# A change to a kernel

A Trainium2 kernel in raw Bass. Each change is traced through the code before it is run; then its result is given, and at the end why.

## The inputs

From the reference program:

~~~python
kernel_name = 'mk_xattn_ffn_d1_seqx_r4_8e1ab7'
~~~

The reference program's inputs, by name, type and shape:

~~~text
x: float32 [64, 256, 256]
ctx_1024: float32 [64, 120, 256]
L0_xattn_Wq: float32 [256, 256]
L0_xattn_bq: float32 [256]
L0_xattn_Wk: float32 [256, 256]
L0_xattn_bk: float32 [256]
L0_xattn_Wv: float32 [256, 256]
L0_xattn_bv: float32 [256]
L0_xattn_ln_gamma: float32 [256]
L0_xattn_ln_beta: float32 [256]
L0_ffn_gate_w: float32 [16, 256]
L0_ffn_expert_w: float32 [16, 256, 256]
L0_ffn_expert_b: float32 [16, 256]
~~~

## The kernel

This version passes the check below. Parts that the changes do not touch are left out, as marked.

~~~python
from contextlib import ExitStack
import concourse.bass as bass
from concourse import mybir
F32 = mybir.dt.float32
F32R = mybir.dt.float32r
BF16 = mybir.dt.bfloat16
I32 = mybir.dt.int32
U32 = mybir.dt.uint32
ALU = mybir.AluOpType
ACT = mybir.ActivationFunctionType
AX_X = mybir.AxisListType.X
P = 128
NB, S, D = 64, 256, 256
SC = 120
NH = 16
E = 16
NT = S // P
KC = D // P
TOK = NB * S
SCALE = (D // NH) ** -0.5
EPS = 1e-5
ROW = D + 4
W_COL, TO_COL, RSTD_COL, NMR_COL = D, D + 1, D + 2, D + 3
H2_COL = ROW
PAD = P
REGION = TOK + 2 * PAD
TILES = TOK // P + E
SPARE = E // 2 * REGION
ROWS = SPARE + E * P
PAD_ID = TOK
OUT_ROWS = TOK + 2 * E * P
PART_ROWS = ROWS + 2 * E * P
U = 8
LEAD, LOOPS = 12, (NB - 4 - 12) // U
V = 16
PAIRS = V // 2
TRIPS = TILES // V
WE_PIECES = 8
LOG_EXP_SET = 6
class Batch:
    def __init__(self, i, c):
        self.i, self.c = i, c
    def __sub__(self, n):
        return Batch(self.i, self.c - n)
    def __add__(self, n):
        return Batch(self.i, self.c + n)
    def exists(self, low=0):
        return self.i is not None or low <= self.c < NB
    def times(self, k, plus=0):
        n = k * self.c + plus
        return n if self.i is None else self.i * (k * U) + n
    def uses(self, bufs, k):
        n = k * (self.c // bufs + 1)
        return n if self.i is None else self.i * (k * U // bufs) + n
    def buf(self, bufs):
        return self.c % bufs
def settle(eng, passed):
    eng.sem_inc(passed, 1)
def dense_steps(eng, step, low, high):
    for s in range(low, LEAD):
        step(Batch(None, s))
    with eng.Fori(0, LOOPS) as i:
        for j in range(U):
            step(Batch(i, LEAD + j))
    for s in range(LEAD + LOOPS * U, high):
        step(Batch(None, s))
def expert_bodies(eng, body, k, peel_first=0, peel_last=0):
    for i in range(peel_first):
        body(k, i)
    with eng.Fori(peel_first, TRIPS - peel_last) as i:
        body(k, i)
    for i in range(TRIPS - peel_last, TRIPS):
        body(k, i)
def pair_number(k, i, j):
    return i * PAIRS + (k * TRIPS * PAIRS + j)
def slot_uses(k, i, j, each, plus=0):
    return i * each + each * (k * TRIPS + j // PAIRS + plus)
def table_reader(nc, eng, table, column, max_val):
    regs = [eng.alloc_register(f"column{column}_{n}") for n in range(V)]
    def read(k, i):
        half = int(isinstance(i, int) and i * V >= P)
        row = (column * 2 + k) * 2 + half
        eng.load(regs, table[row:row + 1, bass.ds(i * V - half * P, V)])
        return [nc.snap(r, min_val=0, max_val=max_val) for r in regs]
    return read
def build(nc, x, ctx_t, wkv_t, wq_t, gate_t, we_t, bkv, be, bq, gamma, beta, out):
    bins = [nc.dram_tensor(f"bins{k}", [ROWS, ROW], F32, kind="Internal").ap() for k in range(2)]
    part = nc.dram_tensor("part", [PART_ROWS, D], F32, kind="Internal").ap()
    bkv_dram = nc.dram_tensor("bkv_dram", [3, 2 * D], BF16, kind="Internal").ap()
    be_dram = nc.dram_tensor("be_dram", [3, E * D], BF16, kind="Internal").ap()
    def parts_as_rows(dram):
        return dram.rearrange("n (p m) -> p n m", p=P)
    with ExitStack() as ctx:
        def sb(name, shape, dt=F32):
            return ctx.enter_context(nc.sbuf_tensor(name, shape, dt))
        def ps(name, shape, dt=F32):
            return ctx.enter_context(nc.psum_tensor(name, shape, dt))
        def sem(name):
            return ctx.enter_context(nc.semaphore(name))
        ident = sb("ident", [P, P])
        ones_row = sb("ones_row", [1, P])
        ones_bf = sb("ones_bf", [P, P], BF16)
        before = sb("before", [P, P], BF16)
        not_before = sb("not_before", [P, P], BF16)
        head_mask = sb("head_mask", [P, KC, P])
        iota_e = sb("iota_e", [P, E])
        id_step = sb("id_step", [P, NT], I32)
        tile_no = sb("tile_no", [P, 2])
        bin_base = sb("bin_base", [P, NT, 2, E])
        eps = sb("eps", [P, 1])
        wkv_head = sb("wkv_head", [P, KC, 2 * D], F32R)
        wkv_rest = sb("wkv_rest", [P, KC, 2 * D], F32R)
        wq = sb("wq", [P, KC, D])
        wg = sb("wg", [P, KC, E])
        we = sb("we", [P, KC, E * D])
        we_head = sb("we_head", [P, KC, E * D], F32R)
        we_rest = we[:].bitcast(F32R)
        bkv_rows = sb("bkv_rows", [P, 2 * D], BF16)
        be_rows = sb("be_rows", [P, E * D], BF16)
# ... lines 120 to 127 left out
        beta_sb = sb("beta_sb", [P, D])
        second_pads = sb("second_pads", [P, E, ROW])
        xh = sb("xh", [P, 2, 4 * NT, D])
        x_sb, h = [xh[:, n].rearrange("p (b t) d -> p b t d", t=NT) for n in range(2)]
        c_sb = sb("c_sb", [P, 4, KC, SC])
        c_head = sb("c_head", [P, 2, KC, SC], F32R)
        c_rest = sb("c_rest", [P, 2, KC, SC], F32R)
        h_t = sb("h_t", [P, KC, NT, P])
        kv = sb("kv", [SC, 2, D])
        q_t = sb("q_t", [P, KC, NT, P])
        kvm = sb("kvm", [P, KC, P])
        att = sb("att", [P, NT, D])
        scaled = sb("scaled", [P, NT, D])
        x_beta = sb("x_beta", [P, 2, NT, D])
        rows = [sb(f"rows{k}", [P, 4, NT, ROW]) for k in range(2)]
        h2_t = sb("h2_t", [P, KC, NT, P])
        st = sb("st", [P, 3, NT, 6])
        mv = sb("mv", [P, 3, 2, NT, 2])
        lnv = sb("lnv", [P, 3, NT])
        rstd = sb("rstd", [P, 2, 2, NT])
        nmr = sb("nmr", [P, NT])
        scores = sb("scores", [P, NT, E])
        top = sb("top", [P, NT, 8])
        top_i = sb("top_i", [P, NT, 8], U32)
        top_f = sb("top_f", [P, NT, 2])
        neg_max = sb("neg_max", [P, NT])
        gap = sb("gap", [P, NT])
# ... lines 155 to 158 left out
        picked = sb("picked", [P, NT * 2, E])
        signed_pos = sb("signed_pos", [P, NT * 2])
        pos = sb("pos", [P, 2, NT, 2], I32)
        ends = sb("ends", [P, 2, E])
        counts = sb("counts", [P, 2, E])
        pad_at = sb("pad_at", [P, 2, E], I32)
        cnt_i = sb("cnt_i", [P, 2, E], I32)
        tiles_i = sb("tiles_i", [P, 2, E], I32)
        tiles_f = sb("tiles_f", [P, 2, E])
        scan = sb("scan", [P, 2, 2, E])
# ... lines 169 to 172 left out
        found = sb("found", [P, 2, 2, 2])
        table = sb("table", [8, P], I32)
        row_in = sb("row_in", [P, V, 2 * ROW])
        wkv = row_in[:].rearrange("p v r -> p (v r)")[:, 4 * D:8 * D].rearrange("p (c n) -> p c n", c=KC)
        put_at = sb("put_at", [P, V], I32)
        row_head = sb("row_head", [P, 2, 2, KC, P], F32R)
        row_rest = sb("row_rest", [P, 2, 2, KC, P], F32R)
# ... lines 180 to 192 left out
        YB = len(ps_y)
        pads = [row_in[:, V // 2:V, :].rearrange("p v r -> p (v r)").rearrange("p (e r) -> p e r", e=E),
                second_pads[:]]
# ... lines 196 to 200 left out
        s_const = sem("pool_constants_made")
# ... lines 202 to 209 left out
        s_init = sem("dram_fill_written")
# ... lines 211 to 222 left out
        s_padfill = sem("pad_row_step")
# ... lines 224 to 257 left out
        s_pad = sem("pad_positions_ready")
        s_padw = [sem(f"pad_rows_written{k}") for k in range(2)]
        s_tab = sem("table_step")
        s_found = sem("table_columns_ready")
        s_tt = sem("table_transposed")
        s_table = sem("table_placed")
        s_in = [sem(f"row_pair_loaded{n}") for n in range(PAIRS)]
        s_rowh = sem("row_pair_normalised")
        s_prt = sem("row_pair_transposed")
        s_rhead = sem("row_heads_ready")
        s_rt = sem("row_pair_copied")
        s_py = sem("pair_multiplied")
        s_y = sem("pair_result_ready")
        s_part = [sem(f"partial_sums_loaded{n}") for n in range(PAIRS)]
        s_sum2 = sem("pair_rows_summed")
        s_put = [sem(f"pair_rows_put{n}") for n in range(PAIRS)]
        x_v = x.rearrange("(n p t) d -> n p t d", p=P, t=NT)
        def batch_of(view, b):
            if b.i is None:
                return view[b.c]
            return view[bass.ds(b.times(1), 1)].rearrange("o p a d -> (o p) a d")
        def pieces(step, each):
            return range(min(step * each, WE_PIECES), min((step + 1) * each, WE_PIECES))
        def piece(n):
            return slice(n * E * D // WE_PIECES, (n + 1) * E * D // WE_PIECES)
        def fill(eng, k, low, high):
            eng.wait_ge(s_pad, 1)
            eng.wait_ge(s_const, 3)
            regs = [eng.alloc_register(f"pad{k}_{e}") for e in range(low, high)]
            eng.load(regs, pad_at[0:1, k, low:high])
            for e, reg in zip(range(low, high), regs):
                at = nc.snap(reg, min_val=0, max_val=SPARE - P)
                eng.dma_start(bins[k][bass.ds(at, P), :], pads[k][:, e, :]).then_inc(s_padw[k], 16)
                if k == 1:
                    eng.dma_start(part[bass.ds(at, P), :], pads[k][:, e, 0:D]).then_inc(s_padw[k], 16)
            for reg in regs:
                eng.free_register(reg)
        block = ctx.enter_context(nc.Block())
        @block.sync
        def _(sp):
            def load(b):
                n = b.buf(4)
                if b.i is not None or b.c >= 4:
                    sp.wait_ge(s_xb, (b - 4).times(1, 1))
                    sp.wait_ge(s_h, (b - 4).times(1, 1))
                    sp.wait_ge(s_crest, (b - 4).times(1, 1))
                sp.dma_start(x_sb[:, n], batch_of(x_v, b)).then_inc(s_x[n], 16)
                sp.dma_start(c_sb[:, n], batch_of(ctx_t, b)).then_inc(s_c[n], 16)
# ... lines 306 to 322 left out
            def prepare_experts(step):
# ... lines 324 to 328 left out
                    sp.wait_ge(s_ebd, 16)
                    sp.dma_start(be_rows[0:65:32, :], be_dram).then_inc(s_eb, 16)
                for n in pieces(step, 4):
                    sp.dma_start(we[:, :, piece(n)],
                                 we_t.rearrange("(c p) n -> p c n", p=P)[:, :, piece(n)]
                                 ).then_inc(s_we[n], 16)
                if step >= LEAD - 8:
                    sp.wait_ge(s_const, 2)
                    q, k = divmod(step - (LEAD - 8), 2)
                    spare = slice(SPARE + 4 * q * P, SPARE + 4 * (q + 1) * P)
                    sp.dma_start(bins[k][spare, :].rearrange("(j p) d -> p j d", p=P),
                                 pads[k][:, 4 * q:4 * q + 4, :]).then_inc(s_init, 16)
                    if k == 1:
                        sp.dma_start(part[spare, :].rearrange("(j p) d -> p j d", p=P),
                                     pads[k][:, 4 * q:4 * q + 4, 0:D]).then_inc(s_init, 16)
            def step(s):
                nxt = s + 4
                if nxt.exists():
                    load(nxt)
                if s.i is None and s.c < LEAD:
                    prepare_experts(s.c)
            dense_steps(sp, step, 0, NB)
            fill(sp, 0, 0, E // 2)
            for n in range(4):
                sp.wait_ge(s_row[n], 64 * (NB // 4))
            sp.wait_ge(s_table, 1)
            first_rows = table_reader(nc, sp, table, 0, ROWS - P)
            def load_partial(j, firsts):
                for t in range(2):
                    sp.dma_start(row_in[:, 2 * j + t, 0:D],
                                 part[bass.ds(firsts[2 * j + t], P), :]).then_inc(s_part[j], 16)
            def load_rows(k, i):
                firsts = first_rows(k, i)
                first_trip = isinstance(i, int) and i == 0
                if first_trip:
                    sp.wait_ge(s_padw[k], (k + 1) * E * 16)
                for j in range(PAIRS):
                    if not (first_trip and k == 0):
                        sp.wait_ge(s_sum2, pair_number(k, i, j) - PAIRS + 1)
                    for t in range(2):
                        sp.dma_start(row_in[:, 2 * j + t, k * ROW:(k + 1) * ROW],
                                     bins[k][bass.ds(firsts[2 * j + t], P), :]).then_inc(s_in[j], 16)
                    if k == 1 and not first_trip:
                        load_partial(j, firsts)
                if first_trip and k == 0:
                    fill(sp, 1, 0, E // 2)
                    fill(sp, 1, E // 2, E)
                if first_trip and k == 1:
                    for j in range(PAIRS):
                        sp.wait_ge(s_put[j], 32 * TRIPS)
                    for j in range(PAIRS):
                        load_partial(j, firsts)
            expert_bodies(sp, load_rows, 0, peel_first=1, peel_last=1)
            expert_bodies(sp, load_rows, 1, peel_first=1, peel_last=1)
            for j in range(PAIRS):
                sp.wait_ge(s_put[j], 2 * 32 * TRIPS)
        @block.gpsimd
        def _(pool):
            steps = [0]
            def done(ins):
                steps[0] += 1
                ins.then_inc(s_step, 1)
                pool.wait_ge(s_step, steps[0])
            done(pool.memset(ident[:], 0.0))
            done(pool.affine_select(out=ident[:], in_=ident[:], compare_op=ALU.not_equal, fill=1.0, base=0,
                                    pattern=[[-1, P]], channel_multiplier=1))
            done(pool.memset(ones_bf[:], 1.0))
            done(pool.memset(ones_row[:], 1.0))
            done(pool.affine_select(out=before[:], in_=ones_bf[:], compare_op=ALU.is_gt, fill=0.0, base=0,
                                    pattern=[[1, P]], channel_multiplier=-1))
            done(pool.affine_select(out=not_before[:], in_=ones_bf[:], compare_op=ALU.is_ge, fill=0.0, base=0,
                                    pattern=[[-1, P]], channel_multiplier=1))
            G = D // NH
            mask = head_mask[:].rearrange("p c (g j) -> p c g j", j=G)
            done(pool.memset(head_mask[:], SCALE))
            done(pool.affine_select(out=mask, in_=mask, compare_op=ALU.is_ge, fill=0.0, base=0,
                                    pattern=[[0, KC], [-G, P // G], [0, G]], channel_multiplier=1))
            done(pool.affine_select(out=mask, in_=mask, compare_op=ALU.is_ge, fill=0.0, base=G - 1,
                                    pattern=[[0, KC], [G, P // G], [0, G]], channel_multiplier=-1))
            done(pool.iota(iota_e[:], [[1, E]], base=0, channel_multiplier=0,
                           allow_small_or_imprecise_dtypes=True))
            done(pool.iota(tile_no[:], [[P, 2]], base=0, channel_multiplier=1,
                           allow_small_or_imprecise_dtypes=True))
            base = bin_base[:].rearrange("p t c (r o) -> p (t c) r o", o=2)
            done(pool.iota(base[:, :, :, 0], [[0, NT * 2], [REGION, E // 2]], base=0, channel_multiplier=0,
                           allow_small_or_imprecise_dtypes=True))
            done(pool.iota(base[:, :, :, 1], [[0, NT * 2], [-REGION, E // 2]], base=1 - REGION,
                           channel_multiplier=0, allow_small_or_imprecise_dtypes=True))
            done(pool.iota(id_step[:], [[0, NT]], base=4 * S, channel_multiplier=0))
            done(pool.memset(rows[1][:, :, :, D:ROW], 0.0))
            ids = rows[1][:].bitcast(I32)[:, :, :, TO_COL]
            pool.iota(ids, [[S, 4], [1, NT]], base=0, channel_multiplier=NT).then_inc(s_const, 1)
            pool.wait_ge(s_w[3], 48)
            def make_pads():
                pool.wait_ge(s_const, 1)
                for k in range(2):
                    i = pool.memset(pads[k], 0.0)
                i.then_inc(s_padfill, 1)
                pool.wait_ge(s_padfill, 1)
                number_pads(E * P)
            def number_pads(first):
                pool.iota(pads[0].bitcast(I32)[:, :, TO_COL], [[P, E]], base=ROWS + first, channel_multiplier=1)
                pool.iota(pads[1].bitcast(I32)[:, :, TO_COL], [[P, E]], base=PAD_ID + first,
                          channel_multiplier=1).then_inc(s_const, 1)
            def context_rest(b):
                pool.wait_ge(s_chead, b.times(1, 1))
                if b.i is not None or b.c >= 2:
                    pool.wait_ge(s_pkv, (b - 2).times(1, 1))
                pool.tensor_tensor(c_rest[:, b.buf(2)], c_sb[:, b.buf(4)],
                                   c_head[:, b.buf(2)].bitcast(F32),
                                   ALU.subtract).then_inc(s_crest, 1)
            context_rest(Batch(None, 0))
            def step(s):
                p = s - 1
                if p.exists():
                    pool.wait_ge(s_x1, p.times(NT, NT))
                if (s + 1).exists():
                    context_rest(s + 1)
                if s.exists():
                    n = s.buf(2)
                    pool.wait_ge(s_x[s.buf(4)], s.uses(4, 16))
                    pool.tensor_tensor(x_beta[:, n], x_sb[:, s.buf(4)],
                                       beta_sb[:].unsqueeze(1).to_broadcast([P, NT, D]),
                                       ALU.add).then_inc(s_xb, 1)
                if s.i is None and s.c == 0:
                    make_pads()
                if s.i is None and s.c >= 1:
                    for n in pieces(s.c - 1, 2):
                        pool.wait_ge(s_whead, n + 1)
                        pool.tensor_tensor(we_rest[:, :, piece(n)], we[:, :, piece(n)],
                                           we_head[:, :, piece(n)].bitcast(F32),
                                           ALU.subtract).then_inc(s_wrest, 1)
                f = s - 3
                if f.exists():
                    r0, r1 = [rows[k][:, f.buf(4)] for k in range(2)]
                    pool.wait_ge(s_w0, f.times(1, 1))
                    pool.tensor_tensor(r1[:, :, W_COL], r0[:, :, W_COL], exp_gap[:], ALU.mult).then_inc(s_w1, 1)
                    if f.i is not None or f.c >= 4:
                        pool.wait_ge(s_row[f.buf(4)], (f - 4).uses(4, 64))
                        ids = r1[:, :, TO_COL].bitcast(I32)
                        pool.tensor_tensor(ids, ids, id_step[:], ALU.add).then_inc(s_id, 1)
                        pool.wait_ge(s_id, (f - 4).times(1, 1))
                    pool.wait_ge(s_w1, f.times(1, 1))
                    pool.wait_ge(s_pos, f.times(1, 1))
                    settle(pool, s_passed[1])
                    for t in range(NT):
                        for k in range(2):
                            pool.indirect_dma_start(
                                out=bins[k], in_=rows[k][:, f.buf(4), t, :],
                                out_offset=bass.IndirectOffsetOnAxis(ap=pos[:, f.buf(2), t, k:k + 1], axis=0),
                                in_offset=None).then_inc(s_row[f.buf(4)], 16)
            dense_steps(pool, step, 0, NB + 3)
            pool.wait_ge(s_init, 16 * 12)
            number_pads(0)
            def put(k, i):
                for j in range(PAIRS):
                    pool.wait_ge(s_sum2, pair_number(k, i, j) + 1)
                    settle(pool, s_passed[1])
                    for t in range(2 * j, 2 * j + 2):
                        pool.indirect_dma_start(
                            out=part if k == 0 else out, in_=y[:, t, :],
                            out_offset=bass.IndirectOffsetOnAxis(ap=put_at[:, t:t + 1], axis=0),
                            in_offset=None).then_inc(s_put[j], 16)
            expert_bodies(pool, put, 0)
            expert_bodies(pool, put, 1)
        @block.tensor
        def _(pe):
            pe.wait_ge(s_const, 1)
            pe.matmul(ps_rank[:, 0:NT * 2 * E], ones_row[:], bin_base[0:1].rearrange("o t c e -> o (t c e)"),
                      start=True, stop=False, skip_group_check=True).then_inc(s_rank0, 1)
            def project_kv(s):
                pe.wait_ge(s_crest, s.times(1, 1))
                if s.i is not None or s.c >= 1:
                    pe.wait_ge(s_kv, (s - 1).times(1, 1))
                elif s.c == 0:
                    pe.wait_ge(s_wkvr, 1)
                    pe.wait_ge(s_kvb, 16)
# ... lines 506 to 521 left out
            def transpose_h(b):
                pe.wait_ge(s_h, b.times(1, 1))
                if b.i is not None or b.c >= 1:
                    pe.wait_ge(s_ht, (b - 1).times(1, 1))
                for c in range(KC):
                    for t in range(NT):
                        mm = pe.transpose(ps_ht[:, c, t, :], h[:, b.buf(4), t, c * P:(c + 1) * P], ident[:])
                mm.then_inc(s_pht, 1)
            def multiply_ktv(b):
                pe.wait_ge(s_kv, b.times(1, 1))
                if b.i is not None or b.c >= 3:
                    pe.wait_ge(s_sc, (b - 3).times(1, 1))
                for c in range(KC):
                    mm = pe.matmul(ktv[:, c * P:(c + 1) * P], kv[:, 0, c * P:(c + 1) * P],
                                   kv[:, 1, c * P:(c + 1) * P], start=True, stop=True)
                mm.then_inc(s_pm, 1)
# ... lines 538 to 548 left out
            def transpose_h2(b):
                pe.wait_ge(s_h2, b.times(1, 1))
                if b.i is not None or b.c >= 1:
                    pe.wait_ge(s_h2t, (b - 1).times(1, 1))
                for c in range(KC):
                    for t in range(NT):
                        mm = pe.transpose(ps_h2t[:, c, t, :], rows[1][:, b.buf(4), t, c * P:(c + 1) * P], ident[:])
                mm.then_inc(s_ph2t, 1)
            def gate(b):
                pe.wait_ge(s_h2t, b.times(1, 1))
                pe.wait_ge(s_m, (b + 2).times(1, 1) if (b + 2).exists() else NB)
                if b.i is None and b.c >= NB - 2:
                    pe.wait_ge(s_sc, b.c)
# ... lines 562 to 568 left out
            def counted(t, weights, b, of):
                return pe.matmul(rank[:, t, :, :], weights[:], onehot[:, b.buf(2), of, :, :],
                                 start=False, stop=False, skip_group_check=True)
            def close_ranks(b):
                pe.wait_ge(s_pick, b.times(1, 1))
                counted(0, not_before, b, 0)
                counted(0, ones_bf, b, 1)
                return counted(1, not_before, b, 1)
            def rank_tokens(b):
                pe.wait_ge(s_oh, b.times(1, 1))
                if b.i is not None or b.c >= 1:
                    close_ranks(b - 1)
                counted(0, before, b, 0)
                counted(1, ones_bf, b, 0)
                counted(1, before, b, 1).then_inc(s_prk, 1)
            def step(s):
                if (s - 1).exists():
                    attend(s - 1)
                if s.exists():
                    transpose_h(s)
                    project_kv(s)
                    project_q(s, 0)
                if (s - 3).exists():
                    rank_tokens(s - 3)
                if (s - 2).exists():
                    transpose_h2(s - 2)
                if s.exists():
                    multiply_ktv(s)
                    project_q(s, 1)
                if (s - 2).exists():
                    gate(s - 2)
# ... lines 600 to 603 left out
            def transpose_rows(k, i, j):
                if k == 0:
                    pe.wait_ge(s_rowh, i * PAIRS + (j + 1))
                else:
                    pe.wait_ge(s_in[j % PAIRS], slot_uses(k, i, j, 32, 1))
                for t in range(2):
                    for c in range(KC):
# ... lines 611 to 616 left out
            def multiply(k, i):
                at = offsets(k, i)
                for j in range(PAIRS):
                    if not (isinstance(i, int) and i == TRIPS - 1 and j == PAIRS - 1):
                        transpose_rows(k, i, j + 1)
                    number = pair_number(k, i, j)
                    pe.wait_ge(s_rt, number + 1)
                    for t in range(2):
                        o = ps_y[j % YB][:, t, :]
# ... lines 626 to 640 left out
        def _(act):
# ... lines 642 to 644 left out
            def context_head(b):
                act.wait_ge(s_c[b.buf(4)], b.uses(4, 16))
                if b.i is not None or b.c >= 2:
                    act.wait_ge(s_pkv, (b - 2).times(1, 1))
                act.activation(c_head[:, b.buf(2)], c_sb[:, b.buf(4)], ACT.Copy).then_inc(s_chead, 1)
# ... lines 650 to 652 left out
            def inverse_root(n, b):
                act.wait_ge(s_mv[n], b.times(1, 1))
                act.activation(lnv[:, n, :], mv[:, n, b.buf(2), :, 1], ACT.Ln, bias=eps[:, 0:1]).then_inc(s_ln[n], 1)
                act.wait_ge(s_ln[n], b.times(1, 1))
                root = rows[0][:, b.buf(4), :, RSTD_COL] if n == 2 else rstd[:, n, b.buf(2), :]
                act.activation(root, lnv[:, n, :], ACT.Exp, scale=-0.5).then_inc(s_rstd[n], 1)
            def copy_q(b, dc):
                act.wait_ge(s_pq, b.times(2, dc + 1))
                if dc == 0 and (b.i is not None or b.c >= 1):
                    act.wait_ge(s_patt, (b - 1).times(1, 1))
                if b.i is None and b.c == 0:
                    act.wait_ge(s_w[2], 32)
                act.activation(q_t[:, dc, :, :].rearrange("p t n -> p (t n)"), ps_q[dc][:, 0:S], ACT.Identity,
                               bias=bq_sb[:, dc:dc + 1]).then_inc(s_q, 1)
            def gate_exps(b):
                act.wait_ge(s_gap, b.times(1, 1))
                if b.i is not None or b.c >= 1:
                    act.wait_ge(s_w1, (b - 1).times(1, 1))
                for t in range(NT):
                    act.activation(exps[:, t, :], scores[:, t, :], ACT.Exp, bias=neg_max[:, t:t + 1],
                                   accum_out=sums[:, t:t + 1])
                act.activation(exp_gap[:], gap[:], ACT.Exp).then_inc(s_exp, 1)
            def normalise_h2(b):
                act.wait_ge(s_nmr[2], b.times(1, 1))
                for t in range(NT):
                    r = rows[0][:, b.buf(4), t, :]
                    a = act.activation(rows[1][:, b.buf(4), t, 0:D], r[:, 0:D], ACT.Identity,
                                       bias=r[:, NMR_COL:NMR_COL + 1], scale=r[:, RSTD_COL:RSTD_COL + 1])
                a.then_inc(s_h2, 1)
            def copy_kv(b):
                act.wait_ge(s_pkv, b.times(1, 1))
                if b.i is not None or b.c >= 1:
                    act.wait_ge(s_pm, (b - 1).times(1, 1))
                act.activation(kv[:].rearrange("p a d -> p (a d)"), ps_kv[0:SC, :], ACT.Copy).then_inc(s_kv, 1)
# ... lines 687 to 695 left out
            def copy_h_t(b):
                act.wait_ge(s_pht, b.times(1, 1))
                if b.i is not None or b.c >= 1:
                    act.wait_ge(s_pq, (b - 1).times(2, 2))
                act.activation(h_t[:], ps_ht[:], ACT.Copy).then_inc(s_ht, 1)
            def copy_h2_t(b):
                act.wait_ge(s_ph2t, b.times(1, 1))
                if b.i is not None or b.c >= 1:
                    act.wait_ge(s_pg, (b - 1).times(1, 1))
                act.activation(h2_t[:], ps_h2t[:], ACT.Copy).then_inc(s_h2t, 1)
            def step(s):
                p, b, f, nxt = s - 1, s - 2, s - 3, s + 1
                if b.exists():
                    inverse_root(2, b)
                if s.exists():
                    copy_h_t(s)
                if b.exists():
                    normalise_h2(b)
                if nxt.exists():
                    inverse_root(0, nxt)
                if s.exists():
                    copy_kv(s)
                if f.exists():
                    gate_exps(f)
                if p.exists():
                    inverse_root(1, p)
                if b.exists():
                    copy_h2_t(b)
                if s.exists():
                    copy_q(s, 0)
                    copy_q(s, 1)
                if nxt.exists():
                    normalise_x(nxt)
                if (s + 2).exists():
                    context_head(s + 2)
                for n in pieces(s.c, 2) if s.i is None and s.c >= 0 else ():
                    act.wait_ge(s_we[n], 16)
                    act.activation(we_head[:, :, piece(n)], we[:, :, piece(n)], ACT.Copy).then_inc(s_whead, 1)
            dense_steps(act, step, -1, NB + 3)
            fill(act, 0, E // 2, E)
            def normalise_rows(i, j):
                act.wait_ge(s_in[j], i * 32 + 32)
                for t in range(2):
                    r = row_in[:, 2 * j + t, :]
                    a = act.activation(r[:, H2_COL:H2_COL + D], r[:, 0:D], ACT.Identity,
                                       bias=r[:, NMR_COL:NMR_COL + 1], scale=r[:, RSTD_COL:RSTD_COL + 1])
                a.then_inc(s_rowh, 1)
            def weigh(k, i, j):
                number = pair_number(k, i, j)
                act.wait_ge(s_py, number + 1)
                if not (isinstance(number, int) and number < PAIRS):
                    act.wait_ge(s_put[j % PAIRS], slot_uses(k, i, j, 32))
                j = j % PAIRS
                for t in range(2):
                    a = act.activation(y[:, 2 * j + t, :], ps_y[j % YB][:, t, :], ACT.Relu,
                                       scale=row_in[:, 2 * j + t, k * ROW + W_COL:k * ROW + W_COL + 1])
                a.then_inc(s_y, 1)
            def first_choice(k, i):
                for j in range(PAIRS):
                    normalise_rows(i, j)
                    if not (isinstance(i, int) and i == 0 and j < 2):
                        weigh(k, i, j - 2)
            def second_choice(k, i):
                for j in range(PAIRS):
                    weigh(k, i, j)
            expert_bodies(act, first_choice, 0, peel_first=2)
            for j in range(PAIRS - 2, PAIRS):
                weigh(0, TRIPS - 1, j)
            expert_bodies(act, second_choice, 1)
        @block.vector
        def _(dve):
            dve.memset(eps[:], EPS).then_inc(s_zero, 1)
            dve.memset(bkv_rows[:].bitcast(U32), 0).then_inc(s_zero, 1)
            def split(src, rest, part, n):
                dve.tensor_copy(part[:, 0, :], src).then_inc(s_split, 1)
                dve.wait_ge(s_split, n + 1)
                dve.tensor_tensor(rest[:, 0, :], src, part[:, 0, :], ALU.subtract).then_inc(s_split, 1)
                dve.wait_ge(s_split, n + 2)
                dve.tensor_copy(part[:, 1, :], rest[:, 0, :]).then_inc(s_split, 1)
                dve.wait_ge(s_split, n + 3)
                dve.tensor_tensor(rest[:, 1, :], rest[:, 0, :], part[:, 1, :], ALU.subtract).then_inc(s_split, 1)
                dve.wait_ge(s_split, n + 4)
                dve.tensor_copy(part[:, 2, :], rest[:, 1, :]).then_inc(s_split, 1)
            def stats(n, b, src):
                for t in range(NT):
                    i = dve.bn_stats(st[:, n, t, :], src[:, t, :])
                i.then_inc(s_st[n], 1)
            def moments(n, b):
                for t in range(NT):
                    i = dve.bn_aggr(mv[:, n, b.buf(2), t, :], st[:, n, t, :])
                i.then_inc(s_mv[n], 1)
            def mean_shift(n, b):
                dve.wait_ge(s_rstd[n], b.times(1, 1))
                r = rows[0][:, b.buf(4)]
                shift_to, root = ((r[:, :, NMR_COL], r[:, :, RSTD_COL]) if n == 2
                                  else (nmr[:], rstd[:, n, b.buf(2), :]))
                dve.scalar_tensor_tensor(out=shift_to, in0=mv[:, n, b.buf(2), :, 0], scalar=-1.0,
                                         in1=root, op0=ALU.mult, op1=ALU.mult).then_inc(s_nmr[n], 1)
            def place(b):
                dve.wait_ge(s_sum, b.times(1, 1))
                if b.i is not None or b.c >= 2:
                    dve.wait_ge(s_row[(b - 2).buf(4)], (b - 2).uses(4, 64))
                signed = signed_pos[:].rearrange("p (t c) -> p t c", t=NT)
                second = rows[0][:, b.buf(4), :, TO_COL].bitcast(I32)
                dve.scalar_tensor_tensor(out=second, in0=signed[:, :, 1], scalar=-1.0, in1=signed[:, :, 1],
                                         op0=ALU.mult, op1=ALU.max)
                dve.scalar_tensor_tensor(out=pos[:, b.buf(2)].rearrange("p t c -> p (t c)"),
                                         in0=signed_pos[:], scalar=-1.0, in1=signed_pos[:],
                                         op0=ALU.mult, op1=ALU.max).then_inc(s_pos, 1)
            def copy_scores(b):
                dve.wait_ge(s_pg, b.times(1, 1))
                if b.i is not None or b.c >= 1:
                    dve.wait_ge(s_exp, (b - 1).times(1, 1))
                dve.tensor_copy(scores[:], logits).then_inc(s_sc, 1)
            def top_values(b):
                for t in range(NT):
                    i = dve.max(top[:, t, :], scores[:, t, :])
                i.then_inc(s_top, 1)
            def score_gaps(b):
                dve.wait_ge(s_top, b.times(1, 1))
                dve.tensor_scalar(neg_max[:], top[:, :, 0], -1.0, None, ALU.mult)
                dve.tensor_tensor(gap[:], top[:, :, 1], top[:, :, 0], ALU.subtract).then_inc(s_gap, 1)
            def top_indices(b):
                for t in range(NT):
                    i = dve.max_index(top_i[:, t, :], top[:, t, :], scores[:, t, :])
                i.then_inc(s_topi, 1)
            def indices_as_floats(b):
                dve.wait_ge(s_topi, b.times(1, 1))
                dve.tensor_copy(top_f[:], top_i[:, :, 0:2]).then_inc(s_topf, 1)
            def mark_experts(b):
                dve.wait_ge(s_topf, b.times(1, 1))
                dve.tensor_tensor(onehot[:, b.buf(2)].rearrange("p t c e -> p (t c) e"),
                                  iota_e[:].unsqueeze(1).to_broadcast([P, NT * 2, E]),
                                  top_f[:].rearrange("p t c -> p (t c)").unsqueeze(2)
                                  .to_broadcast([P, NT * 2, E]), ALU.is_equal).then_inc(s_oh, 1)
            def first_weights(b):
                dve.wait_ge(s_exp, b.times(1, 1))
                dve.reciprocal(rows[0][:, b.buf(4), :, W_COL], sums[:]).then_inc(s_w0, 1)
            def pick_ranks(b):
                dve.wait_ge(s_prk, b.times(1, 1))
                dve.tensor_tensor(picked[:], rank.rearrange("p t c e -> p (t c) e"),
                                  onehot[:, b.buf(2)].rearrange("p t c e -> p (t c) e"),
                                  ALU.mult).then_inc(s_pick, 1)
            def sum_ranks(b):
                dve.wait_ge(s_pick, b.times(1, 1))
                dve.tensor_reduce(signed_pos[:], picked[:], AX_X, ALU.add).then_inc(s_sum, 1)
            def add_attention(b):
                dve.wait_ge(s_patt, b.times(1, 1))
                dve.wait_ge(s_h, b.times(1, 1))
                dve.tensor_tensor(att[:], ps_att[:], h[:, b.buf(4)], ALU.add).then_inc(s_att, 1)
            def mask_ktv(b):
                dve.wait_ge(s_pm, b.times(1, 1))
                if b.i is not None or b.c >= 1:
                    dve.wait_ge(s_patt, (b - 1).times(1, 1))
                dve.tensor_tensor(kvm[:].rearrange("p c n -> p (c n)"), ktv,
                                  head_mask[:].rearrange("p c n -> p (c n)"), ALU.mult).then_inc(s_m, 1)
            def scale(b):
                dve.wait_ge(s_mv[1], b.times(1, 1))
                for t in range(NT):
                    i = dve.scalar_tensor_tensor(out=scaled[:, t, :], in0=att[:, t, :],
                                                 scalar=mv[:, 1, b.buf(2), t, 0:1], in1=gamma_sb[:],
                                                 op0=ALU.subtract, op1=ALU.mult)
                i.then_inc(s_scaled, 1)
            def finish_x1(b):
# ... lines 860 to 864 left out
                for t in range(NT):
                    dve.scalar_tensor_tensor(out=rows[0][:, b.buf(4), t, 0:D], in0=scaled[:, t, :],
                                             scalar=rstd[:, 1, b.buf(2), t:t + 1],
                                             in1=x_beta[:, b.buf(2), t, :], op0=ALU.mult,
                                             op1=ALU.add).then_inc(s_x1, 1)
            def step(s):
                p, b, f, g, nxt = s - 1, s - 2, s - 3, s - 4, s + 1
                if s.i is None and s.c == 0:
                    dve.wait_ge(s_wkvh, 1)
                    dve.tensor_tensor(wkv_rest[:], wkv, wkv_head[:].bitcast(F32), ALU.subtract).then_inc(s_wkvr, 1)
                    dve.wait_ge(s_const, 1)
                if s.i is None and s.c == 1:
                    dve.memset(be_rows[:].bitcast(U32), 0).then_inc(s_zero, 1)
# ... lines 878 to 943 left out
            steps = [0]
            def done(*ins):
                steps[0] += 1
                ins[-1].then_inc(s_tab, 1)
                dve.wait_ge(s_tab, steps[0])
# ... lines 949 to 954 left out
            dve.tensor_scalar(pad_pairs[:, :, :, 1], pairs[:, :, :, 1], -1.0, float(1 - P), ALU.mult,
                              ALU.add).then_inc(s_pad, 1)
            done(dve.tensor_tensor(counts[:], ends[:], base0, ALU.subtract))
            done(dve.tensor_scalar(cnt_i[:], counts[:], float(P - 1), None, ALU.add))
# ... lines 959 to 968 left out
            while d < E:
                done(dve.tensor_copy(scan[:, 1 - a, :, 0:d], scan[:, a, :, 0:d]),
                     dve.tensor_tensor(scan[:, 1 - a, :, d:E], scan[:, a, :, d:E], scan[:, a, :, 0:E - d],
                                       ALU.add))
                a, d = 1 - a, 2 * d
            upto, before_e = scan[:, a], scan[:, 1 - a]
            done(dve.tensor_scalar(sh[:, :, :, 1], sh[:, :, :, 1], -1.0, 1.0, ALU.mult, ALU.add),
                 dve.tensor_scalar(shift[:, :, E], upto[:, :, E - 1], -float(P), float(SPARE), ALU.mult, ALU.add),
                 dve.tensor_tensor(before_e, upto, tiles_f[:], ALU.subtract))
            done(dve.scalar_tensor_tensor(out=shift[:, :, 0:E], in0=before_e, scalar=-float(P),
                                          in1=shift[:, :, 0:E], op0=ALU.mult, op1=ALU.add),
                 dve.tensor_tensor(reached[:], tile_no[:].unsqueeze(1).unsqueeze(3).to_broadcast([P, 2, 2, E]),
                                   upto.unsqueeze(2).to_broadcast([P, 2, 2, E]), ALU.is_ge))
            done(dve.tensor_tensor(delta[:], shift[:, :, 1:E + 1], shift[:, :, 0:E], ALU.subtract),
                 dve.tensor_reduce(found[:, 1], reached[:], AX_X, ALU.add))
            done(dve.tensor_tensor(reached_d[:], reached[:],
                                   delta[:].unsqueeze(2).to_broadcast([P, 2, 2, E]), ALU.mult))
            done(dve.tensor_reduce(found[:, 0], reached_d[:], AX_X, ALU.add))
            done(dve.tensor_tensor(found[:, 0], found[:, 0],
                                   shift[:, :, 0:1].to_broadcast([P, 2, 2]), ALU.add))
            dve.scalar_tensor_tensor(out=found[:, 0], in0=tile_no[:].unsqueeze(1).to_broadcast([P, 2, 2]),
                                     scalar=float(P), in1=found[:, 0], op0=ALU.mult, op1=ALU.add)
            dve.tensor_scalar(found[:, 1], found[:, 1], float(E - 1), float(D), ALU.min,
                              ALU.mult).then_inc(s_found, 1)
            dve.wait_ge(s_tt, 1)
            dve.tensor_copy(table[:], ps_kv[0:8, 0:P]).then_inc(s_table, 1)
            def copy_rows(k, i, j):
                number = pair_number(k, i, j)
                dve.wait_ge(s_prt, number + 1)
                if not (isinstance(number, int) and number < 2):
                    dve.wait_ge(s_py, number - 1)
                if not (isinstance(number, int) and number < YB):
                    dve.wait_ge(s_y, number + 1 - YB)
                dve.tensor_copy(row_head[:, j % 2], ps_rt[j % 2][:]).then_inc(s_rhead, 1)
                dve.wait_ge(s_rhead, number + 1)
                dve.tensor_tensor(row_rest[:, j % 2], ps_rt[j % 2][:], row_head[:, j % 2].bitcast(F32),
                                  ALU.subtract).then_inc(s_rt, 1)
            def sum_rows(k, i, j):
                number = pair_number(k, i, j)
                dve.wait_ge(s_y, number + 1)
                if k == 1:
                    dve.wait_ge(s_part[j % PAIRS], slot_uses(0, i, j, 32, 1))
                pair = slice(2 * (j % PAIRS), 2 * (j % PAIRS) + 2)
                dve.tensor_copy(put_at[:, pair], row_in[:, pair, k * ROW + TO_COL].bitcast(I32))
                dve.tensor_tensor(y[:, pair], y[:, pair], row_in[:, pair, 0:D], ALU.add).then_inc(s_sum2, 1)
            def choice(k, i):
                for j in range(PAIRS):
                    copy_rows(k, i, j)
                    if not (isinstance(i, int) and i == 0 and j < 2):
                        sum_rows(k, i, j - 2)
            for k in range(2):
                expert_bodies(dve, choice, k, peel_first=1)
                for j in range(PAIRS - 2, PAIRS):
                    sum_rows(k, TRIPS - 1, j)
def kernel(**inputs):
    import numpy as np
    import concourse.bacc as bacc
# ... lines 1026 to 1028 left out
    arrays = {
        "x": c(g["x"].reshape(TOK, D)),
        "ctx_t": c(g["ctx_1024"].transpose(0, 2, 1).reshape(NB, KC, P, SC).transpose(0, 2, 1, 3)),
        "wkv_t": c(np.concatenate([g["Wk"].T, g["Wv"].T], axis=1)),
# ... lines 1033 to 1042 left out
    args = [nc.dram_tensor(f"in_{n}", a.shape, mybir.dt.from_np(a.dtype), kind="ExternalInput").ap()
            for n, a in arrays.items()]
    out = nc.dram_tensor("out_rows", (OUT_ROWS, D), F32, kind="ExternalOutput").ap()
    build(nc, *args, out)
    r = run_bass_kernel_spmd(nc, [{f"in_{n}": a for n, a in arrays.items()}], core_ids=[0])
    return r.results[0]["out_rows"][0:TOK].reshape(NB, S, D)
~~~

## The check

Each version is built for the chip and then run in the instruction-level simulator with its race detector on. The run must end, and the outputs must be finite and agree with the reference within bounds. A version can fail by a data race, a semaphore race, a deadlock, NaN or inf, wrong values, a read of memory that it has not written, or a refusal by the build. The simulator fills memory that was never written with NaN and refuses most reads of bytes that still belong to an earlier tile.

## Change 1, to the kernel above

~~~diff
--- before.py
+++ after.py
@@ -29,7 +29,6 @@
 ROWS = SPARE + E * P
 PAD_ID = TOK
 OUT_ROWS = TOK + 2 * E * P
-PART_ROWS = ROWS + 2 * E * P
 U = 8
 LEAD, LOOPS = 12, (NB - 4 - 12) // U
 V = 16
@@ -85,7 +84,6 @@
     return read
 def build(nc, x, ctx_t, wkv_t, wq_t, gate_t, we_t, bkv, be, bq, gamma, beta, out):
     bins = [nc.dram_tensor(f"bins{k}", [ROWS, ROW], F32, kind="Internal").ap() for k in range(2)]
-    part = nc.dram_tensor("part", [PART_ROWS, D], F32, kind="Internal").ap()
     bkv_dram = nc.dram_tensor("bkv_dram", [3, 2 * D], BF16, kind="Internal").ap()
     be_dram = nc.dram_tensor("be_dram", [3, E * D], BF16, kind="Internal").ap()
     def parts_as_rows(dram):
@@ -104,7 +102,7 @@
         not_before = sb("not_before", [P, P], BF16)
         head_mask = sb("head_mask", [P, KC, P])
         iota_e = sb("iota_e", [P, E])
-        id_step = sb("id_step", [P, NT], I32)
+        id_step = sb("id_step", [P, 2, NT], I32)
         tile_no = sb("tile_no", [P, 2])
         bin_base = sb("bin_base", [P, NT, 2, E])
         eps = sb("eps", [P, 1])
@@ -139,7 +137,8 @@
         att = sb("att", [P, NT, D])
         scaled = sb("scaled", [P, NT, D])
         x_beta = sb("x_beta", [P, 2, NT, D])
-        rows = [sb(f"rows{k}", [P, 4, NT, ROW]) for k in range(2)]
+        both_rows = sb("both_rows", [P, 2, 4, NT, ROW])
+        rows = [both_rows[:, k] for k in range(2)]
         h2_t = sb("h2_t", [P, KC, NT, P])
         st = sb("st", [P, 3, NT, 6])
         mv = sb("mv", [P, 3, 2, NT, 2])
@@ -268,7 +267,6 @@
         s_rt = sem("row_pair_copied")
         s_py = sem("pair_multiplied")
         s_y = sem("pair_result_ready")
-        s_part = [sem(f"partial_sums_loaded{n}") for n in range(PAIRS)]
         s_sum2 = sem("pair_rows_summed")
         s_put = [sem(f"pair_rows_put{n}") for n in range(PAIRS)]
         x_v = x.rearrange("(n p t) d -> n p t d", p=P, t=NT)
@@ -288,8 +286,6 @@
             for e, reg in zip(range(low, high), regs):
                 at = nc.snap(reg, min_val=0, max_val=SPARE - P)
                 eng.dma_start(bins[k][bass.ds(at, P), :], pads[k][:, e, :]).then_inc(s_padw[k], 16)
-                if k == 1:
-                    eng.dma_start(part[bass.ds(at, P), :], pads[k][:, e, 0:D]).then_inc(s_padw[k], 16)
             for reg in regs:
                 eng.free_register(reg)
         block = ctx.enter_context(nc.Block())
@@ -338,9 +334,9 @@
                     spare = slice(SPARE + 4 * q * P, SPARE + 4 * (q + 1) * P)
                     sp.dma_start(bins[k][spare, :].rearrange("(j p) d -> p j d", p=P),
                                  pads[k][:, 4 * q:4 * q + 4, :]).then_inc(s_init, 16)
-                    if k == 1:
-                        sp.dma_start(part[spare, :].rearrange("(j p) d -> p j d", p=P),
-                                     pads[k][:, 4 * q:4 * q + 4, 0:D]).then_inc(s_init, 16)
+                    tail = slice(TOK + 4 * (2 * q + k) * P, TOK + 4 * (2 * q + k + 1) * P)
+                    sp.dma_start(out[tail, :].rearrange("(j p) d -> p j d", p=P),
+                                 pads[k][:, 4 * q:4 * q + 4, 0:D]).then_inc(s_init, 16)
             def step(s):
                 nxt = s + 4
                 if nxt.exists():
@@ -353,31 +349,20 @@
                 sp.wait_ge(s_row[n], 64 * (NB // 4))
             sp.wait_ge(s_table, 1)
             first_rows = table_reader(nc, sp, table, 0, ROWS - P)
-            def load_partial(j, firsts):
-                for t in range(2):
-                    sp.dma_start(row_in[:, 2 * j + t, 0:D],
-                                 part[bass.ds(firsts[2 * j + t], P), :]).then_inc(s_part[j], 16)
             def load_rows(k, i):
                 firsts = first_rows(k, i)
                 first_trip = isinstance(i, int) and i == 0
                 if first_trip:
-                    sp.wait_ge(s_padw[k], (k + 1) * E * 16)
+                    sp.wait_ge(s_padw[k], E * 16)
                 for j in range(PAIRS):
                     if not (first_trip and k == 0):
                         sp.wait_ge(s_sum2, pair_number(k, i, j) - PAIRS + 1)
                     for t in range(2):
                         sp.dma_start(row_in[:, 2 * j + t, k * ROW:(k + 1) * ROW],
                                      bins[k][bass.ds(firsts[2 * j + t], P), :]).then_inc(s_in[j], 16)
-                    if k == 1 and not first_trip:
-                        load_partial(j, firsts)
                 if first_trip and k == 0:
                     fill(sp, 1, 0, E // 2)
                     fill(sp, 1, E // 2, E)
-                if first_trip and k == 1:
-                    for j in range(PAIRS):
-                        sp.wait_ge(s_put[j], 32 * TRIPS)
-                    for j in range(PAIRS):
-                        load_partial(j, firsts)
             expert_bodies(sp, load_rows, 0, peel_first=1, peel_last=1)
             expert_bodies(sp, load_rows, 1, peel_first=1, peel_last=1)
             for j in range(PAIRS):
@@ -414,22 +399,25 @@
                            allow_small_or_imprecise_dtypes=True))
             done(pool.iota(base[:, :, :, 1], [[0, NT * 2], [-REGION, E // 2]], base=1 - REGION,
                            channel_multiplier=0, allow_small_or_imprecise_dtypes=True))
-            done(pool.iota(id_step[:], [[0, NT]], base=4 * S, channel_multiplier=0))
-            done(pool.memset(rows[1][:, :, :, D:ROW], 0.0))
-            ids = rows[1][:].bitcast(I32)[:, :, :, TO_COL]
-            pool.iota(ids, [[S, 4], [1, NT]], base=0, channel_multiplier=NT).then_inc(s_const, 1)
+            done(pool.iota(id_step[:], [[0, 2], [0, NT]], base=4 * S, channel_multiplier=0))
+            done(pool.memset(both_rows[:, :, :, :, D:ROW], 0.0))
+            for k in range(2):
+                ids = rows[k].bitcast(I32)[:, :, :, TO_COL]
+                i = pool.iota(ids, [[S, 4], [1, NT]], base=0, channel_multiplier=NT)
+            i.then_inc(s_const, 1)
             pool.wait_ge(s_w[3], 48)
             def make_pads():
                 pool.wait_ge(s_const, 1)
                 for k in range(2):
-                    i = pool.memset(pads[k], 0.0)
-                i.then_inc(s_padfill, 1)
+                    fill = pool.memset(pads[k], 0.0)
+                fill.then_inc(s_padfill, 1)
                 pool.wait_ge(s_padfill, 1)
                 number_pads(E * P)
             def number_pads(first):
-                pool.iota(pads[0].bitcast(I32)[:, :, TO_COL], [[P, E]], base=ROWS + first, channel_multiplier=1)
-                pool.iota(pads[1].bitcast(I32)[:, :, TO_COL], [[P, E]], base=PAD_ID + first,
-                          channel_multiplier=1).then_inc(s_const, 1)
+                for k in range(2):
+                    number = pool.iota(pads[k].bitcast(I32)[:, :, TO_COL], [[P, E]], base=PAD_ID + first,
+                                       channel_multiplier=1)
+                number.then_inc(s_const, 1)
             def context_rest(b):
                 pool.wait_ge(s_chead, b.times(1, 1))
                 if b.i is not None or b.c >= 2:
@@ -465,7 +453,7 @@
                     pool.tensor_tensor(r1[:, :, W_COL], r0[:, :, W_COL], exp_gap[:], ALU.mult).then_inc(s_w1, 1)
                     if f.i is not None or f.c >= 4:
                         pool.wait_ge(s_row[f.buf(4)], (f - 4).uses(4, 64))
-                        ids = r1[:, :, TO_COL].bitcast(I32)
+                        ids = both_rows[:, :, f.buf(4), :, TO_COL].bitcast(I32)
                         pool.tensor_tensor(ids, ids, id_step[:], ALU.add).then_inc(s_id, 1)
                         pool.wait_ge(s_id, (f - 4).times(1, 1))
                     pool.wait_ge(s_w1, f.times(1, 1))
@@ -478,7 +466,7 @@
                                 out_offset=bass.IndirectOffsetOnAxis(ap=pos[:, f.buf(2), t, k:k + 1], axis=0),
                                 in_offset=None).then_inc(s_row[f.buf(4)], 16)
             dense_steps(pool, step, 0, NB + 3)
-            pool.wait_ge(s_init, 16 * 12)
+            pool.wait_ge(s_init, 16 * 16)
             number_pads(0)
             def put(k, i):
                 for j in range(PAIRS):
@@ -486,10 +474,12 @@
                     settle(pool, s_passed[1])
                     for t in range(2 * j, 2 * j + 2):
                         pool.indirect_dma_start(
-                            out=part if k == 0 else out, in_=y[:, t, :],
+                            out=out, in_=y[:, t, :],
                             out_offset=bass.IndirectOffsetOnAxis(ap=put_at[:, t:t + 1], axis=0),
-                            in_offset=None).then_inc(s_put[j], 16)
+                            in_offset=None, compute_op=ALU.bypass if k == 0 else ALU.add).then_inc(s_put[j], 16)
             expert_bodies(pool, put, 0)
+            for j in range(PAIRS):
+                pool.wait_ge(s_put[j], 32 * TRIPS)
             expert_bodies(pool, put, 1)
         @block.tensor
         def _(pe):
@@ -795,10 +785,6 @@
                 dve.wait_ge(s_sum, b.times(1, 1))
                 if b.i is not None or b.c >= 2:
                     dve.wait_ge(s_row[(b - 2).buf(4)], (b - 2).uses(4, 64))
-                signed = signed_pos[:].rearrange("p (t c) -> p t c", t=NT)
-                second = rows[0][:, b.buf(4), :, TO_COL].bitcast(I32)
-                dve.scalar_tensor_tensor(out=second, in0=signed[:, :, 1], scalar=-1.0, in1=signed[:, :, 1],
-                                         op0=ALU.mult, op1=ALU.max)
                 dve.scalar_tensor_tensor(out=pos[:, b.buf(2)].rearrange("p t c -> p (t c)"),
                                          in0=signed_pos[:], scalar=-1.0, in1=signed_pos[:],
                                          op0=ALU.mult, op1=ALU.max).then_inc(s_pos, 1)
@@ -1006,11 +992,11 @@
             def sum_rows(k, i, j):
                 number = pair_number(k, i, j)
                 dve.wait_ge(s_y, number + 1)
-                if k == 1:
-                    dve.wait_ge(s_part[j % PAIRS], slot_uses(0, i, j, 32, 1))
                 pair = slice(2 * (j % PAIRS), 2 * (j % PAIRS) + 2)
-                dve.tensor_copy(put_at[:, pair], row_in[:, pair, k * ROW + TO_COL].bitcast(I32))
-                dve.tensor_tensor(y[:, pair], y[:, pair], row_in[:, pair, 0:D], ALU.add).then_inc(s_sum2, 1)
+                at = dve.tensor_copy(put_at[:, pair], row_in[:, pair, k * ROW + TO_COL].bitcast(I32))
+                if k == 0:
+                    at = dve.tensor_tensor(y[:, pair], y[:, pair], row_in[:, pair, 0:D], ALU.add)
+                at.then_inc(s_sum2, 1)
             def choice(k, i):
                 for j in range(PAIRS):
                     copy_rows(k, i, j)
~~~

### Trace

1. Hunks in diff order.
- `PART_ROWS` and the DRAM tensor `part` go.
- `id_step` becomes [P, 2, NT].
- `rows0` and `rows1` become halves of `both_rows`.
- `s_part` goes.
- `fill` loses its `part` DMAs, so `s_padw[1]` gets E increments of 16.
- The spare setup writes a `tail` of `out` for both k instead of `part`, on `s_init`.
- SP's `load_partial` and its waits on `s_put` go; the `s_padw` wait becomes `E * 16`.
- Pool clears and numbers both halves of `both_rows`, and numbers both pads from `PAD_ID`.
- The id update covers both k.
- The `s_init` wait becomes 16 * 16.
- `put` always targets `out`, with bypass for k = 0 and add for k = 1, and a wait on every `s_put` between.
- `place` no longer writes `TO_COL` of `rows[0]`.
- `sum_rows` adds only for k = 0.

2. Layout of `both_rows`. Each old tensor held 4*2*260*4 = 8320 bytes per partition; the new one holds 16640. `id_step` grows by 8 bytes. `rows[k]` is now an access pattern, [P, 4, NT, ROW], and uses such as `rows[0][:, b.buf(4), t, 0:D]` index it the same way. The memset of `both_rows[:, :, :, :, D:ROW]` has free counts 2, 4, 2, 4; the first three have steps 2080, 520, 260 and fold into 16 steps of 260. Even unfolded there are four free dims, which the Trainium skill's SBUF page gives as the operand's layout (start address plus a 4-D tensor pattern). No obstacle.

3. Does Pool's new memset of `rows[0]` columns meet another engine? DVE and ACT write W, RSTD and NMR there. DVE's step 0 does `dve.wait_ge(s_const, 1)`, and `finish_x1` acts on s - 1, so its first write comes at step 1. ACT's `inverse_root(2, b)` waits on `s_mv[2]`, computed after x1. The memset is closed by `done`, and the iotas precede the `s_const` increment. The first iota (k = 0) has no increment of its own. Each Q7 core takes instructions in order, and the second's completion needs every core, so it covers the first. The Pool id reader also follows `pool.wait_ge(s_const, 1)` in `make_pads`. Ordered.

4. Id values. The iota gives 256*n + t + 2*p for buffer n, matching `"(n p t) d -> n p t d"`. At batch 4, buffer 0, Pool waits `s_row[0]` for `(f - 4).uses(4, 64)` = 64: four scatters of 16. It then adds `id_step` = 1024 to both halves: batch 4 starts at token 1024. At batch 63 (buffer 3) fifteen additions give 768 + 15360 = 16128 = 63*256. The operands are [P, 2, NT] int32 on both sides, and the GPSIMD page makes an all-int32 add exact. `pool.wait_ge(s_id, (f - 4).times(1, 1))` makes it complete before the scatters. For batches 0 to 3 the initial ids stand.

5. `place` lost its write of `rows[0]` TO_COL. Does anything else still write there, or lose a wait? The waits on `s_sum` and `s_row` stay for `pos`, and `pos` is still the incremented instruction. No remaining printed DVE or ACT line writes TO_COL of `rows[0]`. The body of `finish_x1` is partly left out, but its printed write is 0:D. The scatter of `rows[0]` therefore carries the token id into `bins[0]`.

6. Pads and the tail. Steps 4 to 11 give q = 0..3, k = 0..1. Tail slices are TOK + 512*(2q + k), 512 rows each: 0..511 up to 3584..4095, ending at TOK + 4096 = OUT_ROWS. Source and destination are [128, 4, 256]. Two DMAs per step times eight is 16, so `16 * 16` is the full count. Only then does `number_pads(0)` overwrite ids, so no init read of pads is still running. SP reads the pads after `s_const` 2, after the memset. Third increment of `s_const` is the second `number_pads`, which `fill` awaits with 3.

7. Are pad destinations unique? Spare rows carry TOK + 2048 + 128e + p, filled pads TOK + 128e + p. Each pad row lies in at most one tile of a bin, so within one k no destination repeats. The DMA page warns that repeated indices in an accumulating scatter lose additions, and that accumulates beside other accesses of the same bytes lose writes. Tokens are also unique per k: one row per token in each bin.

8. k = 0 against k = 1 on `out`. TRIPS = 144 // 16 = 9. Each pair j issues two DMAs per trip, so `s_put[j]` ends k = 0 at 288 = `32 * TRIPS`. Pool waits for that on all eight before `expert_bodies(pool, put, 1)`. It is the total issued thus far, so partial engine counts cannot satisfy it. Every accumulate reads rows whose bypass write has landed. Pad rows that k = 0 never wrote hold the zeros of the tail, ordered before by Pool's `s_init` wait. Could this wait deadlock? It depends only on DMAs Pool has already issued; none of them need k = 1.

9. Legality of the add: the DMA page allows per-element accumulate on SWDGE only, and `pool.indirect_dma_start` is that path; `y` and `out` are both F32, so there is no cast. `compute_op` is the only new argument; for k = 0 it is bypass, a plain write.

10. `sum_rows` for k = 1: is `y` complete when Pool scatters? ACT writes `y` and increments `s_y`; DVE waits `s_y` number + 1, copies `put_at`, increments `s_sum2`; Pool waits on that. The chain holds through the small copy. Reuse of `y` and `put_at`: `weigh` waits `s_put[j]` at `slot_uses(k, i, j, 32)`, which at k = 1, i = 0 is 288, and at i = 8 is 544, the scatters of the previous trip; DVE's `put_at` write follows `s_y`. For k = 0 the copy precedes the tensor_tensor on the same in-order queue, and the increment sits on the later one.

11. `row_in` reuse in k = 1: loads of columns 260..519 wait `s_sum2` at number - 7. ACT's scale read ends before `s_y`, PE's transposes before that, and the `put_at` copy is the incremented read. Columns 0..259 are no longer overwritten or read in k = 1.

12. `s_padw`: k = 0 gets 8 from SP and 8 from ACT, 256 in all; k = 1 gets 16 DMAs from SP, 256. `E * 16` = 256 fits both; the old second count of 512 went with the `part` DMAs. SP's last wait of `2 * 32 * TRIPS` = 576 still matches.

13. Sum: `out` gets x1 + w0*relu from k = 0, then + w1*relu. The old path formed the same sum from a reloaded partial. Pads have W = 0 and zero data, so finite tails result. Names: the local `fill` in `make_pads` shadows only inside it; `s_part` and `part` have no remaining printed use.

14. Weighing: no fault found. The riskiest new access is the accumulate's read of `out`, closed by `pool.wait_ge(s_put[j], 32 * TRIPS)` and, for pad rows, the `s_init` wait. What remains is how the race detector treats unordered accumulating scatters on distinct rows; their rows are disjoint. A pass is expected.

Verdict before the run: it passes the check (chance of passing: 85 in 100).

### Result

The version passed the check. It also gave the right result on a Trainium2 chip.

## Why change 1 passed

A near version deadlocked:

~~~text
DeadlockException: Deadlock detected!
simulate(): machine quiescent with 13 timeline(s) still parked — deadlock:
  The program has branches, so an instruction said to be still to come may never run.
  Core 0: SP is stuck at I-906 (EventSemaphore, just before kernel.py:361): pad_rows_written1 (Sem193) is 256 and must be >= 512. Everything found on this core that adds to it has run; SP I-600 (DMACopy, kernel.py:288) is the last in program order.
[cut]
~~~

From that version to this one:

~~~diff
--- before.py
+++ after.py
@@ -354,5 +354,5 @@
                 first_trip = isinstance(i, int) and i == 0
                 if first_trip:
-                    sp.wait_ge(s_padw[k], (k + 1) * E * 16)
+                    sp.wait_ge(s_padw[k], E * 16)
                 for j in range(PAIRS):
                     if not (first_trip and k == 0):
~~~

The place most easily broken is a count. `fill(sp, 1, ...)` used to issue two DMAs per expert on `s_padw[1]`, one into `bins[1]` and one into `part`: 16 experts × 2 × 16 = 512. With the `part` DMA gone, 16 DMAs × 16 = 256 remain. `sp.wait_ge(s_padw[k], E * 16)` asks for exactly 256 for both k. The near version kept `(k + 1) * E * 16`, which is 512 at k = 1; its message says `pad_rows_written1` "is 256 and must be >= 512" and that everything found that adds to it has run. The rule, that a wait must not exceed what is ever added, is shown by code and message.

The other risk is the accumulate into `out`. The DMA page says an accumulating DMA reads its destination and writes it later, that other writes in between are lost, and that the earlier DMA's semaphore must be awaited. Pool's `pool.wait_ge(s_put[j], 32 * TRIPS)` (288, every k = 0 increment) stands before the k = 1 scatters. Pad rows that k = 0 did not write have the tail zeros, covered by `pool.wait_ge(s_init, 16 * 16)`. Removing either wait: not run. The simulator passed this version, and separately a chip gave the right result.

The trace in hindsight. Step 12 decided the point the near run tests: a total of 256 for each k, the old 512 gone with the `part` DMAs. Step 8 closed the accumulate, with 9 trips × 32 = 288.

Step 13 is false in "`s_part` and `part` have no remaining printed use": `part` is still a parameter of `split`, used as `part[:, 0, :]`. Only the DRAM tensor of that name has no printed use left.

Step 3's "`finish_x1` acts on s - 1" rests on DVE step lines left out. Step 11's PE reads rest on the left-out part of `transpose_rows`.

Step 14's doubt about the race detector and accumulating scatters on distinct rows is settled for this version by the pass.

To carry over. When a change removes DMAs that increment a semaphore, recount what each wait on it can still reach. When a scatter turns into an accumulate, find the completion wait on every earlier write of the same rows.
